# A change to a kernel

A Trainium2 kernel in Tile. Each change is traced through the code before it is run; then its result is given, and at the end why.

## The inputs

From the reference program:

~~~python
kernel_name = 'mk_cond_resid_d1_seqx_r2_c37050'
_drawn_inputs = setup_inputs
def setup_inputs(seed: int=0):
    np.random.seed(seed)
    _w = jnp.asarray
    def _rec_inputs():
        import jax
        import jax.numpy as jnp
        _rk = jax.random.key(seed)
        x = 7.22e-05 + 1 * jax.random.normal(jax.random.fold_in(_rk, 1), (8, 512, 1024), jnp.float32)
        _lenS = 512 - jax.random.randint(jax.random.fold_in(_rk, 7), (8,), 0, max(1, 512 // 4) + 1, jnp.int32)
        _lenS2 = 512 - jax.random.randint(jax.random.fold_in(_rk, 8), (8,), 0, max(1, 512 // 4) + 1, jnp.int32)
        cond_2048 = jax.random.bernoulli(jax.random.fold_in(_rk, 11), 0.5063, (8, 1024)).astype(jnp.float32)
        return (x, cond_2048)
    x, cond_2048 = _rec_inputs()
    def _L0_cond_setup():
        import jax, jax.numpy as jnp
        import numpy as np
        NH = 8
        NEG = -1e+30
        key = jax.random.key(seed)
        k1, k2, k3, k4 = jax.random.split(key, 4)
        B, D, T = (4, 512, 1024)
        x = jax.random.normal(k1, (B, D, T), dtype=jnp.float32)
        mask = jax.random.randint(k2, (B, T), 0, 2).astype(jnp.float32)
        lim = float(np.sqrt(6.0 / (D + D)))
        Wq = jax.random.uniform(k3, (D, D), dtype=jnp.float32, minval=-lim, maxval=lim)
        Wo = jax.random.uniform(k4, (D, D), dtype=jnp.float32, minval=-lim, maxval=lim)
        return {'x': x, 'mask': mask, 'Wq': Wq, 'Wo': Wo}
    _L0_cond_all = _L0_cond_setup()
    _L0_cond_in = {k: v for k, v in _L0_cond_all.items() if k in ('Wq', 'Wo')}
    del _L0_cond_all
    return {'x': x, 'cond_2048': cond_2048, 'L0_cond_Wq': _L0_cond_in['Wq'], 'L0_cond_Wo': _L0_cond_in['Wo']}
def setup_inputs(seed=0):
    import zlib
    import numpy as np
    out = dict(_drawn_inputs(seed))
    spreads = {}
    factors = {}
    for name, (base, spread) in spreads.items():
        noise = np.random.default_rng([zlib.crc32(name.encode()), seed]).standard_normal(out[name].shape)
        drawn = base * np.exp(spread * noise) if base else spread * noise
        out[name] = jnp.asarray(drawn.astype(out[name].dtype))
    for name, factor in factors.items():
        out[name] = (out[name] * factor).astype(out[name].dtype)
    return out
~~~

## The kernel

This version passes the check below. Parts that the changes do not touch are left out, as marked.

~~~python
import math
from collections import defaultdict, deque
from contextlib import ExitStack
import concourse.bass as bass
import concourse.tile as tile
from concourse import mybir
from concourse.masks import make_identity
from concourse._compat import with_exitstack
F32 = mybir.dt.float32
I32 = mybir.dt.int32
BF16 = mybir.dt.bfloat16
AF = mybir.ActivationFunctionType
ALU = mybir.AluOpType
AX = mybir.AxisListType
PSUM = bass.MemoryType.PSUM
DRAM = bass.MemoryType.DRAM
NH = 8
NEG = -1e30
BIG = 3.0e38
Q = 32
SHORT = 536
LONG = 576
TINY = 1e-26
@with_exitstack
def attention_of_all_tokens(ctx, tc, x, mask, out, ident, wqT, woT):
    nc = tc.nc
    B, D, T = x.shape
    P = 128
    DK = D // NH
    SCALE = 1.0 / math.sqrt(DK)
    ND = D // P
    NT = T // P
    NB = 512
    NN = T // NB
    G = NB // P
    A = P // Q
    sb = ctx.enter_context(tc.tile_pool(name="gsb", bufs=2))
    ps = ctx.enter_context(tc.tile_pool(name="gps", bufs=2, space=PSUM))
    dr = ctx.enter_context(tc.tile_pool(name="gdr", bufs=2, space=DRAM))
    def bank(name):
        return ps.tile([P, NB], F32, tag="t", name=name, bufs=4)
    xs, cqs, ncs, npens = {}, {}, {}, {}
    def load_batch(b):
        xs[b] = []
        for c in range(ND):
            xt = sb.tile([P, T], F32, tag="x", name=f"x_{b}_{c}", bufs=ND)
            nc.sync.dma_start(xt, x[b, c * P : (c + 1) * P, :])
            xs[b].append(xt)
    def load_mask(b):
        cq = sb.tile([P, NT], F32, tag="cq", name=f"cq_{b}")
        with nc.allow_non_contiguous_dma(reason="a column of the mask"):
            nc.sync.dma_start(cq, mask[b].rearrange("(t p) -> p t", p=P))
        n = sb.tile([P, NB], F32, tag="nc", name=f"nc_{b}")
# ... lines 54 to 59 left out
        npen = sb.tile([P, T], F32, tag="npen", name=f"npen_{b}")
# ... lines 61 to 64 left out
    def prep_tasks(b, pr):
        nm = f"{b}_{pr}"
        qT = sb.tile([P, T], F32, tag="qT", name=f"qT_{nm}", bufs=1)
        def project(n):
# ... lines 69 to 81 left out
            for h in range(2):
                rows = slice(h * DK, (h + 1) * DK)
                q2 = sb.tile([P, T], F32, tag="q2", name=f"q2_{nm}_{h}", bufs=3)
# ... lines 85 to 87 left out
                k2 = sb.tile([P, NB], F32, tag="k2", name=f"k2_{nm}_{h}", bufs=3)
                nc.gpsimd.tensor_tensor(k2, q2[:, 0:NB], ncs[b], ALU.mult)
                q2s[b, pr, h], k2s[b, pr, h] = q2, k2
        def values():
            v = sb.tile([P, T], F32, tag="v", name=f"v_{nm}", bufs=1)
            nc.vector.transpose(
                v.rearrange("p (j b) -> p b j", j=Q), qT.rearrange("p (b j) -> p b j", j=Q)
            )
            vds[b, pr] = dr.tile([P, T], F32, tag="vd", name=f"vd_{nm}", bufs=3)
            nc.sync.dma_start(vds[b, pr], v)
        return [lambda n=n: project(n) for n in range(NN)] + [values]
    vds = {}
    def spread(b, pr, h):
        if (b, pr) not in vds:
            return
        v4 = sb.tile([P, DK, T // Q], F32, tag="v4", name=f"v4_{b}_{pr}_{h}", bufs=2)
        for a in range(A):
            nc.sync.dma_start(
                v4[a * Q : (a + 1) * Q, :, :].rearrange("i (d j) b -> i d (j b)", d=2),
                vds[b, pr][h * DK : (h + 1) * DK, :].rearrange("(d i) n -> i d n", i=Q),
            )
        v4s[b, pr, h] = v4
    es, rs, sums, ris, tes, rbs, cTs, avs = {}, {}, {}, {}, {}, {}, {}, {}
    def scores(u):
# ... lines 112 to 114 left out
        s = ps.tile([P, T], F32, tag="s", name=f"s_{nm}")
# ... lines 116 to 124 left out
        if c == 0:
            sums[b, pr, h] = sb.tile([P, NT], F32, tag="sum", name=f"sum_{nm}")
            rs[b, pr, h] = sb.tile([P, T // Q, NT, Q], F32, tag="r", name=f"r_{nm}")
        e = sb.tile([P, T], F32, tag="e", name=f"e_{nm}", bufs=3)
        least = sb.tile([P, 1], F32, tag="least", name=f"least_{nm}", bufs=4)
# ... lines 130 to 136 left out
    def turn(u):
        b, pr, h, c = u
        nc.vector.transpose(
            rs[b, pr, h][:, :, c, :], es.pop(u).rearrange("p (b j) -> p b j", j=Q)
        )
    def invert(head):
        ris[head] = sb.tile([P, NT], F32, tag="ri", name="ri_%d_%d_%d" % head)
        nc.vector.reciprocal(ris[head], sums.pop(head))
    def shares(head):
# ... lines 146 to 148 left out
        pt = bank(f"pr_{nm}")
        nc.tensor.transpose(pt[:NT, :P], ri, ident)
        rt = sb.tile([NT, P], F32, tag="rt", name=f"rt_{nm}")
        nc.scalar.copy(rt, pt[:NT, :P])
        row = dr.tile([NT, P], F32, tag="row", name=f"row_{nm}")
        nc.sync.dma_start(row, rt)
        if h == 0:
            rbs[b, pr] = sb.tile([P, T], F32, tag="rb", name=f"rb_{nm}", bufs=1)
# ... lines 157 to 160 left out
    def attend(head, part):
# ... lines 162 to 166 left out
        av = avs[head]
# ... lines 168 to 180 left out
        rows = slice(h * DK, (h + 1) * DK)
        if h == 0:
            tes[b, pr] = [
                sb.tile([P, NT, A, Q], F32, tag=f"te{m}", name=f"te{m}_{nm}", bufs=1)
                for m in range(2)
            ]
            cTs[b, pr] = [
                sb.tile([P, NB], F32, tag="cT", name=f"cT_{nm}_{n}", bufs=10) for n in range(NN)
# ... lines 189 to 208 left out
    def output(b, ec, n):
        nm = f"{b}_{ec}_{n}"
        cols = slice(n * NB, (n + 1) * NB)
        xr = sb.tile([P, NB], F32, tag="xr", name=f"xr_{nm}")
# ... lines 213 to 222 left out
        o = sb.tile([P, NB], F32, tag="o", name=f"o_{nm}")
# ... lines 224 to 226 left out
    order = [(b, pr) for b in range(B) for pr in range(ND)]
    heads = [(b, pr, h) for b, pr in order for h in range(2)]
    preps, outs = deque(), deque()
    with tc.manual_schedule():
# ... lines 231 to 236 left out
        last = None
        for i in range(len(heads) + 1):
            head = heads[i] if i < len(heads) else None
            before = heads[i - 1] if i else None
            if head:
# ... lines 242 to 246 left out
                elif pr == ND - 2 and b + 1 < B:
                    load_batch(b + 1)
                    load_mask(b + 1)
            for s in range(NT // 2):
                for c in (2 * s, 2 * s + 1):
                    if head:
                        scores((*head, c))
                    if last:
                        turn(last)
                        if last[3] == NT - 1:
                            invert(last[:3])
                    last = (*head, c) if head else None
                if s in (1, 2) and before:
                    attend(before, s - 1)
                    if s == 2 and order.index(before[:2]) + 1 < len(order):
                        spread(*order[order.index(before[:2]) + 1], before[2])
                if s in (0, 3):
                    if preps:
# ... lines 265 to 271 left out
def attention_of_kept_tokens(ctx, tc, x, mask, wq, wo, out, ident, wqT, woT, verdict, flag):
    nc = tc.nc
    B, D, T = x.shape
    P = 128
    DK = D // NH
    SCALE = 1.0 / math.sqrt(DK)
    ND = D // P
    NT = T // P
    NB = 512
    NN = T // NB
    A = P // Q
    NQ = 4
    G16 = D // Q
    TQ = T // A
    KQ = TQ // Q
    XB = 4
    GB = 6
    OB = 4
    WARM = 5
    NC = -(-LONG // P)
    LAST = NC - 1
    LP = LAST * P
    W = NC * P
    WQ = LP + DK
    R = LP + Q
    assert LP < SHORT <= LP + Q and LONG == LP + DK and DK == P // 2
    NK = KH = END = 0
    sizes, places, slots = [], [], []
    heads = [slice(h * DK, (h + 1) * DK) for h in range(2)]
    def fit_to(n):
        nonlocal NK, KH, END
        NK, KH, END = n, n // 2, n - LP
        assert 0 < END <= Q
        sizes[:] = [P] * LAST + [Q]
        places[:] = [slice(Q + c * P, Q + (c + 1) * P) for c in range(LAST)] + [slice(0, Q)]
        slots[:] = [slice(c * P, (c + 1) * P) for c in range(LAST)] + [slice(NK - Q, NK)]
    sb = ctx.enter_context(tc.tile_pool(name="fsb", bufs=2))
    ps = ctx.enter_context(tc.tile_pool(name="fps", bufs=2, space=PSUM))
    dr = ctx.enter_context(tc.tile_pool(name="fdr", bufs=2, space=DRAM))
    keep = ctx.enter_context(tc.tile_pool(name="keep", bufs=1))
    within = keep.tile([P, Q], F32, name="within")
    key = keep.tile([P, NC], F32, name="key")
    kept = keep.tile([P, B], F32, name="kept")
    origin = keep.tile([P, NT], I32, name="origin")
    block_origin = keep.tile([P, B, KQ], I32, name="block_origin")
    pads = keep.tile([P, B, NC], F32, name="pads")
    pens = keep.tile([P, B, NC], F32, name="pens")
    blanks = keep.tile([P, B, NC], F32, name="blanks")
    low = keep.tile([P, 2, LAST], F32, name="low")
    lowest = keep.tile([P, Q], F32, name="lowest")
    sums = [keep.tile([P, 2, NC], F32, name=f"sums_{i}") for i in range(2)]
    ris = [keep.tile([P, Q], F32, name=f"ris_{i}") for i in range(2)]
    turned = keep.tile([B * A, KQ, B * A], F32, name="turned")
    tick = keep.tile([1, 1], F32, name="tick")
    mark_of = keep.tile([1, 1], F32, name="mark_of")
    seen = {}
    ranks = dr.tile([B * A, TQ], F32, name="ranks", bufs=1)
    first_ranks = dr.tile([A, TQ], F32, name="first_ranks", bufs=1)
    rows_of_x = [dr.tile([T + 1, D], F32, name=f"xd_{b}", bufs=1) for b in range(B)]
    def bank(name, tag="t"):
        return ps.tile([P, NB], F32, tag=tag, name=name, bufs=2)
    weights = {}
    xs, xbars, xins, xcs, searches = {}, {}, {}, {}, {}
    stores = [[], []]
    homes_of_x = [keep.tile([P, G16, TQ], F32, name=f"x_{i}") for i in range(XB)]
    for b in range(B):
        xs[b] = homes_of_x[b % XB]
    def by_quarter(t, a):
        return t.rearrange("(g f) (a n) -> a f g n", f=Q, a=A)[a]
    def load_half(b, r):
        cols = slice(r * TQ // 2, (r + 1) * TQ // 2)
        for a in range(A):
            nc.sync.dma_start(
                xs[b][a * Q : (a + 1) * Q, :, cols], by_quarter(x[b], a)[:, :, cols]
            )
    def turn(b, i):
        n = TQ // NQ
        xt = sb.tile([P, n // Q, D], F32, tag="xt", name=f"xt_{b}_{i}", bufs=2)
        nc.vector.transpose(
            xt.rearrange("p k (g f) -> p k g f", f=Q),
            xs[b][:, :, i * n : (i + 1) * n].rearrange("p g (k t) -> p k g t", t=Q),
        )
        def store():
            to = rows_of_x[b][:T, :].rearrange("(p k) c -> p k c", p=P)
            nc.sync.dma_start(to[:, i * n // Q : (i + 1) * n // Q, :], xt)
        stores[1].append(store)
    first = homes_of_x[XB - 1].rearrange("p (d r) n -> p d (r n)", d=ND)
    def load_first():
        for r in range(2):
            cols = slice(r * T // 2, (r + 1) * T // 2)
            for d in range(ND):
                nc.sync.dma_start(first[:, d, cols], x[0, d * P : (d + 1) * P, cols])
    def turn_first():
        for a in range(A):
            tag, bufs = ("e", 4) if a > 1 else ("xt", 2)
            xt = sb.tile([P, 2, D], F32, tag=tag, name=f"xt_0_{a}", bufs=bufs)
            for r in range(2):
                pt = bank(f"x_{a}_{r}", ("t", "av")[r])
                at = a * TQ + r * P
                for d in range(ND):
                    nc.tensor.transpose(
                        pt[:, d * P : (d + 1) * P], first[:, d, at : at + P], ident
                    )
                (nc.scalar.copy, nc.vector.tensor_copy)[r](xt[:, r, :], pt)
                nc.sync.dma_start(rows_of_x[0][at : at + P, :], xt[:, r, :])
    def add_first(d):
        if d == 0:
            xbars[0] = sb.tile([P, ND], F32, tag="xbar", name="xbar_0")
        nc.vector.tensor_reduce(xbars[0][:, d : d + 1], first[:, d, :], axis=AX.X, op=ALU.add)
    def end_rows(b):
        nc.gpsimd.dma_start(rows_of_x[b][T : T + 1, :], seen["zero"])
    def add_features(b, i):
        if i == 0:
            xbars[b] = sb.tile([P, G16], F32, tag="xbar", name=f"xbar_{b}")
        cols = slice(i * ND, (i + 1) * ND)
        nc.vector.tensor_reduce(xbars[b][:, cols], xs[b][:, cols, :], axis=AX.X, op=ALU.add)
    def place_ranks(b):
        rank = sb.tile([P, T], F32, tag="rank", name=f"rank_{b}", bufs=1)
        found = sb.tile([P, NC], F32, tag="found", name=f"found_{b}")
        if b:
            source = sb.tile([P, NC], I32, tag="source", name=f"source_{b}")
        else:
            source = keep.tile([P, NC], I32, name="source_0")
        searches[b] = rank, found, source
    def load_ranks(b, queue=None):
        place_ranks(b)
        of = ranks[b * A : (b + 1) * A, :] if b else first_ranks
        (queue or nc.sync).dma_start(
            searches[b][0], of.rearrange("a n -> (a n)").partition_broadcast(P)
        )
    def search(b, i, by_sign=False):
        rank, found, source = searches[b]
        junk = sb.tile([P, T], BF16, tag="junk", name=f"junk_{b}_{i}", bufs=1)
        col = slice(i, i + 1)
        n = T - i * P
        if by_sign:
# ... lines 408 to 423 left out
    def hold(at):
        if at:
            pair, c = at
            e = es[pair, c]
            nc.gpsimd.tensor_copy(tick, e[0:1, 0, 0, 0:1] if c < LAST else e[0:1, 0, 0:1])
    def gather(b, i, at=None):
# ... lines 430 to 433 left out
        xin = sb.tile([P, D], F32, tag="xin", name=f"xin_{b}_{i}", bufs=NC)
# ... lines 435 to 441 left out
    def place_tokens(b):
        if b not in xcs:
            xcs[b] = sb.tile([P, ND, NK + 1], F32, tag="xc", name=f"xc_{b}", bufs=2)
# ... lines 445 to 449 left out
        pt = bank(f"xc_{b}_{i}", tag)
# ... lines 451 to 460 left out
    def put_mean(b):
        place_tokens(b)
        if b == 0:
            nc.vector.tensor_scalar(xcs[b][:, :, NK], xbars[0], 1.0 / T, None, ALU.mult)
            return
        pm = bank(f"mean_{b}")
        for q in range(A):
            nc.tensor.matmul(
                pm[q * Q : (q + 1) * Q, :ND], within, xbars[b][:, q::A], start=True, stop=True
            )
        nc.vector.tensor_scalar(xcs[b][:, :, NK], pm[:, :ND], 1.0 / T, None, ALU.mult)
    qTs, qms, vs, tops, biases, shares = {}, {}, {}, {}, {}, {}
    def project(pair, hf, late=False):
        b, pr = pair
        nm = f"{b}_{pr}"
        if hf == 0:
            qTs[pair] = sb.tile([P, WQ], F32, tag="qT", name=f"qT_{nm}", bufs=2)
# ... lines 478 to 491 left out
    def copy_queries(pair, hf, pq):
        qT, nm = qTs[pair], "%d_%d" % pair
        note(nc.scalar.copy(qT[:, hf * KH : (hf + 1) * KH], pq[:, :KH]))
        if hf == 1:
            nc.scalar.copy(
                qT[:, NK:WQ], pq[:, KH - (WQ - NK) : KH]
            )
            qms[pair] = sb.tile([P, 1], F32, tag="qm", name=f"qm_{nm}", bufs=4)
            nc.vector.tensor_copy(qms[pair], pq[:, KH : KH + 1])
    pqs, ended = {}, {}
    def sweep(pair, k):
        b, pr = pair
        nm = f"{b}_{pr}"
        if k == 0:
            qTs[pair] = sb.tile([P, WQ], F32, tag="qT", name=f"qT_{nm}", bufs=2)
            pqs[pair] = [bank(f"pq_{nm}_{hf}") for hf in range(2)]
        for d in range(ND):
            for r in range(2):
# ... lines 510 to 512 left out
                for h in range(2):
# ... lines 514 to 521 left out
                    if k == 1 and ended:
                        tc.add_manual_dep(mm.ins, ended.pop("by"), behind, reason="other row tiles' banks")
        if k:
            finish_queries(pair, pqs.pop(pair))
    def finish_queries(pair, pq):
        qT = qTs[pair]
        for hf in range(2):
            note(nc.scalar.copy(qT[:, hf * KH : (hf + 1) * KH], pq[hf][:, :KH]))
        nc.scalar.copy(
            qT[:, NK:WQ], pq[1][:, KH - (WQ - NK) : KH]
        )
        qms[pair] = sb.tile([P, 1], F32, tag="qm", name="qm_%d_%d" % pair, bufs=4)
        nc.vector.tensor_copy(qms[pair], pq[1][:, KH : KH + 1])
    def turn_values(pair, by=None):
        nm = "%d_%d" % pair
        qT = qTs[pair]
        v = vs[pair] = sb.tile([P, NC, P], F32, tag="v", name=f"v_{nm}", bufs=2)
# ... lines 539 to 553 left out
    def square(pair):
        sq = sb.tile([P, NC, P], F32, tag="sq", name="sq_%d_%d" % pair, bufs=1)
        nc.scalar.activation(sq, vs[pair], AF.Square)
        return sq
    def top_of(pair, sq):
        nm = "%d_%d" % pair
        lengths = sb.tile([P, 2 * NC], F32, tag="len", name=f"len_{nm}")
        nc.vector.tensor_reduce(
            lengths,
            sq.rearrange("p c (h d) -> p (c h) d", h=2),
            axis=AX.X,
            op=ALU.add,
        )
        tops[pair] = sb.tile([P, 1], F32, tag="top", name=f"top_{nm}")
        nc.vector.tensor_reduce(tops[pair], lengths, axis=AX.X, op=ALU.max)
    def bias_of(pair, first=False):
# ... lines 570 to 573 left out
        else:
            pt = ps.tile([P, 2, NB], F32, tag="s", name=f"top_{nm}")
        top = tops.pop(pair)
        m = sb.tile([P, 1], F32, tag="m", name=f"m_{nm}")
# ... lines 578 to 592 left out
        biases[pair] = sb.tile([P, NC], F32, tag="bias", name=f"bias_{nm}")
        nc.vector.tensor_scalar(biases[pair], pens[:, b, :], m, None, ALU.add)
    def blank_share(pair):
        b, pr = pair
        nm = f"{b}_{pr}"
        share = sb.tile([P, NC], F32, tag="share", name=f"share_{nm}")
        nc.scalar.activation(share, biases[pair], AF.Exp)
        nc.vector.tensor_tensor(share, share, blanks[:, b, :], ALU.mult)
        nc.vector.tensor_tensor(share, pads[:, b, :], share, ALU.subtract)
        shares[pair] = share
# ... lines 603 to 605 left out
    def note(read):
        reader[0] = reader[0] or read.ins.name
    raw, latest = {}, {}
    def products(pair, c):
        qT, nm = qTs[pair], "%d_%d_%d" % (*pair, c)
        if c < LAST:
            s = [ps.tile([P, 2, NB], F32, tag="s", name=f"s_{nm}_{h}") for h in range(2)]
# ... lines 613 to 625 left out
        else:
            s = ps.tile([P, 2, NB], F32, tag="s", name=f"s_{nm}")
# ... lines 628 to 638 left out
    def scores(pair, c):
        if (pair, c) not in raw:
            products(pair, c)
        of = raw.pop((pair, c))
        nm = "%d_%d_%d" % (*pair, c)
        acc = sums[pair[1] % 2]
        if c < LAST:
            e = sb.tile([P, 2, 2, KH], F32, tag="e", name=f"e_{nm}", bufs=4)
        else:
            e = sb.tile([P, 2, KH], F32, tag="el", name=f"el_{nm}")
# ... lines 649 to 660 left out
    def weigh(pair, c, cross):
# ... lines 662 to 666 left out
        for r in range(2):
            rows = slice(r * DK, (r + 1) * DK)
            hf = r ^ cross
            for h in range(2):
# ... lines 671 to 677 left out
                if reader[1]:
                    tc.add_manual_dep(mm.ins, reader[1], behind, reason="other row tiles' banks")
                    reader[1] = None
    def weigh_behind(pair, before, c):
        cross = c in (2, 4)
        if c == 0 and not before:
            return
        reader[1], reader[0] = reader[0] or (c != 1 and pair and latest["by"]), None
        if c == 0:
            weigh(before, LAST - 1, cross)
            weigh(before, LAST, cross)
            return
        if c > 1:
            weigh(pair, c - 2, cross)
        weigh(pair, c - 1, cross)
    def place_contexts(pair):
        cTs[pair] = sb.tile([P, NK], F32, tag="cT", name="cT_%d_%d" % pair, bufs=2 * ND - 1)
        return cTs[pair]
    def end_values(pair):
        cT = place_contexts(pair)
        for hf, av in enumerate(avs.pop(pair)):
            read = nc.scalar.copy(cT[:, hf * KH : (hf + 1) * KH], av[:, :KH])
        ended["by"] = read.ins.name
    def end_values_last(pair):
        cT = place_contexts(pair)
        for hf, av in enumerate(avs.pop(pair)):
            cols = slice(hf * KH, (hf + 1) * KH)
            nc.vector.tensor_tensor(cT[:, cols], av[:, :KH], plain[pair][:, cols], ALU.mult)
        nc.vector.tensor_copy(cT[:, NK - 1 : NK], qms.pop(pair))
    def spread(pair, inv):
        rb = sb.tile([P, W], F32, tag="rb", name="rb_%d_%d" % pair)
        rbs[pair] = rb.rearrange("p (c a j) -> p a c j", a=A, j=Q)
        plain[pair] = rb
        for at, n in ((0, LAST), (LAST, 1)):
# ... lines 712 to 722 left out
    def inverses(pair):
        b, pr = pair
        acc, ri = sums[pr % 2], ris[pr % 2]
        nc.vector.tensor_tensor(
            acc, acc, shares.pop(pair).unsqueeze(1).to_broadcast([P, 2, NC]), ALU.add
        )
        inv = ri[:, : 2 * NC].rearrange("p (h c) -> p h c", h=2)
        nc.vector.tensor_scalar(inv[:, :, :LAST], acc[:, :, :LAST], TINY, None, ALU.max)
        nc.vector.reciprocal(inv[:, :, :LAST], inv[:, :, :LAST])
        nc.vector.tensor_copy(inv[:, :, LAST], acc[:, :, LAST])
        return inv
    def keep_lowest(pair):
        acc = sums[pair[1] % 2]
        nc.vector.tensor_tensor(low, low, acc[:, :, :LAST], ALU.min)
    def invert(pair):
# ... lines 738 to 740 left out
        rt = sb.tile([P, Q], F32, tag="rt", name=f"rt_{b}_{pr}")
        nc.vector.transpose(rt, ri)
        keep_lowest(pair)
        row = dr.tile([P, Q], F32, tag="row", name=f"row_{b}_{pr}")
        nc.sync.dma_start(row, rt)
        rb = sb.tile([P, A, NC * Q], F32, tag="rb", name=f"rb_{b}_{pr}")
        for h in range(2):
            part = row.rearrange("(a q) j -> a (q j)", a=A)[:, h * NC * Q : (h + 1) * NC * Q]
            nc.sync.dma_start(rb[h * DK : (h + 1) * DK], part.partition_broadcast(DK))
        rbs[pair] = rb.rearrange("p a (c j) -> p a c j", j=Q)
    def sum_last(pair):
        rb = rbs[pair]
        end = rb[:, 0, LAST, :]
        nc.vector.tensor_tensor(end, end, rb[:, A // 2, LAST, :], ALU.add)
        nc.vector.tensor_tensor(lowest, lowest, end, ALU.min)
        nc.vector.tensor_scalar(end, end, TINY, None, ALU.max)
        nc.vector.reciprocal(end, end)
    def contexts(pair):
        sum_last(pair)
        cT, rb = cTs[pair], rbs.pop(pair)
        full = cT[:, :LP].rearrange("p (c a j) -> p a c j", a=A, j=Q)
        nc.vector.tensor_tensor(full, full, rb[:, :, :LAST, :], ALU.mult)
        nc.vector.tensor_tensor(cT[:, LP:], cT[:, LP:], rb[:, 0, LAST, :END], ALU.mult)
        nc.vector.tensor_copy(cT[:, NK - 1 : NK], qms.pop(pair))
    ods, gs = {}, {}
    def place_outputs(b):
        if b not in ods:
            ods[b] = dr.tile([R, D], F32, tag="od", name=f"od_{b}")
        return ods[b]
    def output(b, i, ahead=False):
        n = sizes[i]
        parts = P // n
        w = D // parts
        po = bank(f"po_{b}_{i}")
        for pr in range(ND):
            for j in range(parts):
                nc.tensor.matmul(
                    po[j * n : (j + 1) * n, :w],
# ... lines 779 to 784 left out
        oc = sb.tile([P, D], F32, tag="oc", name=f"oc_{b}_{i}", bufs=OB)
        made = nc.scalar.copy(oc[:, :w], po[:, :w])
        if not ahead:
            note(made)
        nc.gpsimd.dma_start(od[places[i], :].rearrange("n (j w) -> j n w", j=parts), oc[:, :w])
    partials = {}
    def begin_output(b, i, tag="t"):
        n = sizes[i]
        parts = P // n
        w = D // parts
        if tag == "t":
            po = bank(f"pa_{b}_{i}")
        else:
            po = ps.tile([P, 2, NB], F32, tag=tag, name=f"pa_{b}_{i}")[:, 0, :]
        for pr in range(ND - 1):
            for j in range(parts):
                nc.tensor.matmul(
                    po[j * n : (j + 1) * n, :w],
                    cTs[b, pr][:, slots[i]],
                    woT[:, pr, j * w : (j + 1) * w],
                    start=(pr == 0),
                    stop=(pr == ND - 2),
                )
        pa = sb.tile([P, D], F32, tag="xin", name=f"pa_{b}_{i}", bufs=NC)
        note(nc.scalar.copy(pa[:, :w], po[:, :w]))
        partials[i] = pa
    def end_output(b, i, tag):
        n = sizes[i]
        parts = P // n
        w = D // parts
        od = place_outputs(b)
        po = bank(f"po_{b}_{i}", tag)
        for j in range(parts):
            nc.tensor.matmul(
                po[j * n : (j + 1) * n, :w],
                cTs[b, ND - 1][:, slots[i]],
                woT[:, ND - 1, j * w : (j + 1) * w],
                start=True,
                stop=True,
            )
        oc = sb.tile([P, D], F32, tag="oc", name=f"oc_{b}_{i}", bufs=OB)
        nc.vector.tensor_tensor(oc[:, :w], po[:, :w], partials[i][:, :w], ALU.add)
        nc.sync.dma_start(od[places[i], :].rearrange("n (j w) -> j n w", j=parts), oc[:, :w])
    def place_blocks():
        for a in range(A):
            nc.vector.tensor_copy(
                block_origin[a * Q : (a + 1) * Q, :, :],
                turned.rearrange("t k (b a) -> t b k a", a=A)[:, :, :, a],
            )
        by_chunk = turned[:, :, (B - 1) * A : B * A].rearrange("t (h k) a -> t k a h", h=2)
        for k in range(A):
            nc.vector.tensor_copy(
                origin[k * Q : (k + 1) * Q, :].rearrange("t (a h) -> t a h", h=2),
                by_chunk[:, k, :, :],
            )
    def fetch(b, i, at):
        hold(at)
        g = sb.tile([P, D], F32, tag="g", name=f"g_{b}_{i}", bufs=GB)
        nc.gpsimd.indirect_dma_start(
            out=g,
            out_offset=None,
            in_=ods[b],
            in_offset=bass.IndirectOffsetOnAxis(ap=block_origin[:, b, i : i + 1], axis=0),
        )
        gs[b, i] = g
    def finish_block(b, i):
        whole = sb.tile([P, G16, Q], F32, tag="whole", name=f"whole_{b}_{i}", bufs=2)
        nc.vector.transpose(whole, gs.pop((b, i)).rearrange("p (g f) -> p g f", f=Q))
        part = xs[b][:, :, i * Q : (i + 1) * Q]
        nc.gpsimd.tensor_tensor(part, whole, part, ALU.add)
        n = KQ // 2
        if (i + 1) % n == 0:
            cols = slice((i + 1 - n) * Q, (i + 1) * Q)
            def store():
                for a in range(A):
                    nc.sync.dma_start(
                        by_quarter(out[b], a)[:, :, cols], xs[b][a * Q : (a + 1) * Q, :, cols]
                    )
            stores[0].append(store)
    def load_last():
        xs[B] = homes_of_x[B % XB].rearrange("p (d r) n -> p d (r n)", d=ND)
        for d in range(ND):
            nc.sync.dma_start(xs[B][:, d, :], x[B - 1, d * P : (d + 1) * P, :])
    def fetch_last(b, of):
        for i in of:
            tag, bufs = ("xin", NC) if i < NT - GB else ("g", GB)
            g = sb.tile([P, D], F32, tag=tag, name=f"g_{b}_{i}", bufs=bufs)
            rows = min(R, Q + (i // 2 + 1) * TQ)
            nc.gpsimd.indirect_dma_start(
                out=g,
                out_offset=None,
                in_=ods[b][:rows, :],
                in_offset=bass.IndirectOffsetOnAxis(ap=origin[:, i : i + 1], axis=0),
            )
            gs[b, i] = g
    def finish_tokens(b, i):
        xr = xs[B][:, :, i * P : (i + 1) * P]
        pt = bank(f"o_{b}_{i}", ("t", "av")[i % 2])
        for d in range(ND):
            cols = slice(d * P, (d + 1) * P)
            nc.tensor.transpose(pt[:, cols], gs[b, i][:, cols], ident)
        nc.vector.tensor_tensor(xr, pt.rearrange("p (d t) -> p d t", d=ND), xr, ALU.add)
        if i in (3, 5, 7):
            cols = slice((0 if i == 3 else i - 1) * P, (i + 1) * P)
            nc.sync.dma_start(
                out[b, :, cols].rearrange("(d p) t -> p d t", p=P), xs[B][:, :, cols]
            )
    def issue_stores():
        for store in stores[1]:
            store()
        stores[1] = stores[0]
        stores[0] = []
    pairs = [(b, pr) for b in range(B) for pr in range(ND)]
    def place_row(nm, e):
        weights[nm, e] = sb.tile([P, D], F32, tag="g", name=f"{nm}_{e}", bufs=GB)
    def load_row(w, nm, e):
        if (nm, e) not in weights:
            place_row(nm, e)
        nc.sync.dma_start(weights[nm, e], w[e * P : (e + 1) * P, :])
    def load_wo():
        for e in range(ND):
            load_row(wo, "wo", e)
    def turn_weights(wT, nm, d):
        pt = bank(f"{nm}_t{d}")
        for e in range(ND):
            nc.tensor.transpose(
                pt[:, e * P : (e + 1) * P], weights[nm, e][:, d * P : (d + 1) * P], ident
            )
        note(nc.scalar.copy(wT[:, d, :], pt))
    def turn_row(wT, nm, e):
        pt = bank(f"{nm}_r{e}")
        for d in range(ND):
            cols = slice(d * P, (d + 1) * P)
            nc.tensor.transpose(pt[:, cols], weights[nm, e][:, cols], ident)
        note(nc.scalar.copy(wT[:, :, e * P : (e + 1) * P], pt.rearrange("p (d f) -> p d f", d=ND)))
    def early():
        BA = B * A
        mrow = keep.tile([BA, TQ], F32, name="mrow")
        nc.sync.dma_start(mrow, mask.rearrange("b (a n) -> (b a) n", a=A))
        load_first()
        make_identity(nc, ident)
        ones = keep.tile([BA, P], F32, name="ones")
        nc.gpsimd.memset(ones, 1.0)
        upto = sb.tile([P, 3, TQ], F32, tag="e", name="upto", bufs=4)
        order = upto[:, 2, :]
        plainly = sb.tile([P, 2, TQ], F32, tag="g", name="plainly", bufs=GB)
        at = keep.tile([P, 2], F32, name="at")
        at_first = keep.tile([P, 2], F32, name="at_first")
        fold = keep.tile([P, 1], F32, name="fold")
        before = keep.tile([BA, B, A], F32, name="before")
        same = keep.tile([BA, B], F32, name="same")
        def count(t, pattern, mult):
            nc.gpsimd.iota(
                t,
                pattern=pattern,
                base=0,
                channel_multiplier=mult,
                allow_small_or_imprecise_dtypes=True,
            )
        def where(t, src, pattern, op, base, mult):
            nc.gpsimd.affine_select(
                t, src, pattern=pattern, compare_op=op, fill=0.0, base=base, channel_multiplier=mult
            )
        count(order, [[1, TQ]], 0)
        count(at_first, [[P, 2]], 1)
        count(at, [[A, 2]], KQ)
        for k in range(A):
            nc.gpsimd.memset(fold[k * Q : (k + 1) * Q, :], float(k * (1 - KQ * Q)))
        where(same, ones[:, :B], [[-A, B]], ALU.is_ge, 0, 1)
        where(same, same, [[A, B]], ALU.is_ge, A - 1, -1)
        nc.gpsimd.tensor_copy(before, same.unsqueeze(2).to_broadcast([BA, B, A]))
        where(before, before, [[A, B], [1, A]], ALU.is_gt, 0, -1)
        count(key, [[P, NC]], 1)
        for ri in ris:
            nc.gpsimd.memset(ri, 1.0)
        for h in range(2):
            nc.vector.tensor_scalar(
                plainly[:, h, :], order, at_first[:, h : h + 1], None, ALU.is_ge
            )
        totals = keep.tile([BA, 2], F32, name="totals")
        spread = sb.tile([BA, 3, TQ], F32, tag="e", name="spread", bufs=4)
        odd = spread[:, 2, :]
        nc.vector.tensor_reduce(totals[:, 0:1], mrow, axis=AX.X, op=ALU.add)
        nc.vector.tensor_tensor(odd, mrow, mrow, ALU.mult)
        nc.vector.tensor_tensor(odd, odd, mrow, ALU.not_equal)
        nc.vector.tensor_reduce(totals[:, 1:2], odd, axis=AX.X, op=ALU.add)
        nc.vector.tensor_copy(spread[:, 0:2, :], totals.unsqueeze(2).to_broadcast([BA, 2, TQ]))
        nc.vector.tensor_scalar(at, at, fold, None, ALU.add)
        for h in range(2):
            nc.vector.tensor_scalar(upto[:, h, :], order, at[:, h : h + 1], None, ALU.is_ge)
        pt = bank("mcol_t")
# ... lines 976 to 979 left out
        mcol = keep.tile([P, 2 * BA], F32, name="mcol")
        nc.scalar.copy(mcol, pt[:, : 2 * BA])
        def rank_rows(nm, n, by, tag="t"):
# ... lines 983 to 1000 left out
        first_rank = keep.tile([A, TQ], F32, name="first_rank_row")
# ... lines 1002 to 1008 left out
        most = keep.tile([P, 2], F32, name="most")
        nc.vector.tensor_scalar(most[:, 1:2], pk[:, B : B + 1], float(T), None, ALU.mult)
        nc.vector.tensor_scalar(key[DK:P, LAST:NC], key[DK:P, LAST:NC], float(-DK), None, ALU.add)
        seen["between"] = keep.tile([P, NC], F32, name="between")
        nc.vector.tensor_scalar(seen["between"], key, 0.5, None, ALU.add)
        nc.vector.tensor_reduce(most[:, 0:1], kept, axis=AX.X, op=ALU.max)
        nc.vector.tensor_tensor(most[:, 0:1], most[:, 0:1], most[:, 1:2], ALU.add)
        nc.vector.tensor_scalar(verdict, most[:, 0:1], float(2 * T), None, ALU.min)
        nc.vector.tensor_reduce(
            within, ident.rearrange("p (a f) -> p f a", a=A), axis=AX.X, op=ALU.add
        )
        seen["zero"] = sb.tile([1, D], F32, tag="oc", name="zero", bufs=OB)
        nc.gpsimd.memset(seen["zero"], 0.0)
        end_rows(0)
        turn_first()
        pr = rank_rows("rank_t", BA, upto)
        rank = keep.tile([BA, TQ], F32, name="rank_row")
        nc.scalar.copy(rank, pr[:BA, :TQ])
        nc.scalar.copy(
            rank[:A, :].rearrange("p (t k) -> p k t", k=KQ),
            first_rank.rearrange("p (k t) -> p k t", k=KQ),
        )
        nc.gpsimd.dma_start(ranks, rank)
        seen["mrow"], seen["rank"] = mrow, rank
        for e in range(2):
            load_row(wq, "wq", e)
# ... lines 1035 to 1037 left out
        for b in range(B):
            nc.vector.tensor_scalar(pads[:, b, :], key, kept[:, b : b + 1], None, ALU.is_ge)
        nc.vector.tensor_scalar(pens, pads, NEG, None, ALU.mult)
        for i in range(NC):
            if i < ND:
                add_first(i)
            search(0, i, True)
        warm(WARM)
        turn_row(wqT, "wq", 0)
    def mark(nm, copy=None):
        pt = bank(f"mark_{nm}")
        nc.tensor.matmul(
            pt[heads[0], 0:1], ident[heads[0], heads[0]], ident[heads[0], 0:1], start=True, stop=True
        )
        note((copy or nc.vector.tensor_copy)(mark_of, pt[0:1, 0:1]))
    def warm(n, w=4):
        pt = bank("warm")[:, : w * P].rearrange("p (d f) -> p d f", d=w)
        for i in range(n):
            nc.tensor.matmul(
                pt, ident, ident.unsqueeze(1).to_broadcast([P, w, P]), start=True, stop=True
            )
    def count_blanks():
        for c in range(LAST):
            nc.vector.tensor_scalar(blanks[:, :, c], kept, -1.0, float(NK), ALU.mult, ALU.add)
        nc.vector.tensor_scalar(
            blanks[:DK, :, LAST], kept[:DK, :], -1.0, float(KH), ALU.mult, ALU.add
        )
        nc.vector.tensor_scalar(blanks[:DK, :, LAST], blanks[:DK, :, LAST], 0.0, None, ALU.max)
        nc.vector.tensor_scalar(
            blanks[DK:P, :, LAST], kept[DK:P, :], -1.0, float(NK), ALU.mult, ALU.add
        )
        nc.vector.tensor_scalar(
            blanks[DK:P, :, LAST], blanks[DK:P, :, LAST], float(KH), None, ALU.min
        )
    def place_all():
        mrow, rank = seen["mrow"], seen["rank"]
        homes = sb.tile([B * A, 2, TQ], F32, tag="oc", name="homes", bufs=OB)
        home, wrap = homes[:, 0, :], homes[:, 1, :]
        seen["home"] = home
        nc.vector.tensor_scalar(home, rank, float(-NK), None, ALU.add)
        nc.vector.tensor_tensor(
            home.rearrange("p (t k) -> p t k", k=KQ),
            home.rearrange("p (t k) -> p t k", k=KQ),
            mrow.rearrange("p (k t) -> p t k", k=KQ),
            ALU.mult,
        )
        nc.vector.tensor_scalar(home, home, float(NK - 1 + Q), None, ALU.add)
        nc.vector.tensor_scalar(wrap, home, float(R), float(-NK), ALU.is_ge, ALU.mult)
        nc.vector.tensor_tensor(home, home, wrap, ALU.add)
    def turn_places():
        nc.vector.transpose(turned, seen["home"].rearrange("p (t k) -> p k t", k=KQ))
    def plan():
        todo = defaultdict(list)
        held = {}
        def put(b, pr, c, task, *args, rank=0):
            todo[b, pr, c].append((rank, task, args))
        def squares(pair):
            held[pair] = square(pair)
        for p, (b, pr) in enumerate(pairs[:-1]):
            ahead = pairs[p + 1]
            if p:
                put(b, pr, 1, sweep, ahead, 1, rank=5)
            put(b, pr, 2, turn_values, ahead, rank=5)
            early = pr in (1, 2) or not b and pr < 3
            put(b, pr, 2 if early else 3, squares, ahead, rank=7.9 if early else 5)
            put(b, pr, 3, lambda pair: top_of(pair, held.pop(pair)), ahead, rank=0 if early else 7.9)
            put(b, pr, 4, bias_of, ahead, rank=-1 if 0 < b < B - 1 else 6.4)
            put(b, pr, 4, blank_share, ahead, rank=6.5)
        for n in range(1, B):
            b = n - 2
            if n == 1:
# ... lines 1109 to 1113 left out
                turned = [(0, 2, 2), (0, 2, 2), (0, 2, 3), (0, 2, 4), (0, 2, 4)]
            else:
                put(b, 1, 3, load_ranks, n)
                put(b, 2, 0, load_half, n, 0)
# ... lines 1118 to 1127 left out
            def rank_in(slot):
                return 4 if slot[2] == 1 else 8
            for i in range(NQ):
                put(*turns[i], turn, n, i, rank=rank_in(turns[i]))
                put(*feats[i], add_features, n, i, rank=rank_in(feats[i]))
            for i in range(NC):
                put(*finds[i], search, n, i, rank=rank_in(finds[i]))
                put(*takes[i], gather, n, i, (takes[i][:2], takes[i][2]), rank=2)
                by = nc.scalar.copy if turned[i] == (0, 2, 3) else None
                put(*turned[i], collect, n, i, "t", by, rank=5.5 if i in (0, 2) else 6.5)
            put(*mean, put_mean, n, rank=5.5)
        for b in range(B - 1):
            nxt = b + 1
            if b < B - 2:
# ... lines 1142 to 1150 left out
                ends = [(nxt + 1, *at) for at in ends]
            else:
                put(nxt, 0, 4, output, b, 0, rank=6)
                put(nxt, 1, 2, output, b, LAST, rank=6)
                put(nxt, 1, 3, output, b, 1, rank=6)
                put(nxt, 1, 4, output, b, 2, rank=6)
                put(nxt, 1, 4, output, b, 3, rank=6.2)
                slots = [(2, 0), (2, 1), (2, 2), (2, 2), (2, 3), (2, 3), (2, 4), (2, 4)]
                ends = [(2, 3), (2, 4), (2, 4), (3, 1), (3, 1), (3, 1), (3, 2), (3, 2)]
                slots = [(nxt, *at) for at in slots]
                ends = [(nxt, *at) for at in ends]
            for i in range(NT):
                put(*slots[i], fetch, b, i, (slots[i][:2], slots[i][2]), rank=3)
            for i, at in enumerate(ends):
                put(*at, finish_block, b, i, rank=8)
        last = B - 1
        put(last, 1, 3, load_last)
        for i, j in enumerate((0, 1, LAST)):
            put(last, 3, 2 + i, begin_output, last, j, rank=7)
        for d in range(ND):
            put(0, 3, 3 + d // 2, turn_weights, woT, "wo", d, rank=7)
        for at in ((0, 0), (0, 1), (last, 0)):
            put(*at, 3, mark, "%d_%d" % at, nc.scalar.copy if at == (0, 1) else None, rank=6)
        put(0, 2, 1, load_wo)
        for r in range(2):
            put(1, r, 1, load_half, 0, r, rank=8)
        for e in (2, 3):
            put(0, 0, e - 1, turn_row, wqT, "wq", e, rank=4)
        put(0, 1, 0, place_all, rank=8)
        put(0, 1, 0, turn_places, rank=8.1)
        put(0, 2, 0, place_blocks, rank=8)
        return todo
    def late(n):
# ... lines 1184 to 1192 left out
        for e in range(2, ND):
            place_row("wq", e)
        nc.gpsimd.tensor_copy(weights["wq", 2][:, 0:1], xins[0][LAST - 1][:, 0:1])
        for e in range(2, ND):
            load_row(wq, "wq", e)
# ... lines 1198 to 1200 left out
        copies = (nc.scalar.copy, nc.vector.tensor_copy)
        warm(3)
        for i in range(NC):
            collect(0, i, ("t", "av")[i % 2], copies[i % 2])
            if i < 2:
                warm(1, 2)
            if i * P + sizes[i] >= KH > i * P:
                project(pairs[0], 0)
        put_mean(0)
# ... lines 1210 to 1221 left out
        inv = None
        for p, pair in enumerate(pairs):
            b, pr = pair
            before = pairs[p - 1] if p else None
            final = p + 1 == len(pairs)
            for c in range(NC):
                scores(pair, c)
                if c == 0 and before and not final:
                    sweep(pairs[p + 1], 0)
                tasks = sorted(todo[b, pr, c], key=lambda t: t[0])
                for rank, task, args in tasks:
                    if rank < 0:
                        task(*args)
                weigh_behind(pair, before, c)
                if c == 0 and before:
                    end_values(before)
                    if final:
                        inv = inverses(before)
                    else:
                        invert(before)
                for rank, task, args in tasks:
# ... lines 1243 to 1258 left out
                issue_stores()
        last = pairs[-1]
        weigh_behind(None, last, 0)
        inv = inverses(last)
        spread(last, inv)
        begin_output(B - 1, LAST - 1, "s")
        issue_stores()
        issue_stores()
        sum_last(last)
        end_values_last(last)
        for j, i in enumerate((LAST, 0, 1)):
            end_output(B - 1, i, ("t", "av")[j % 2])
        fetch_last(B - 1, range(2))
        begin_output(B - 1, LAST - 2, "s")
        for j, i in enumerate((LAST - 1, LAST - 2)):
            end_output(B - 1, i, ("av", "t")[j])
        fetch_last(B - 1, range(2, NT))
        warm(2)
        keep_lowest(last)
        worst = sb.tile([P, 2], F32, tag="worst", name="worst")
        nc.vector.tensor_reduce(
            worst[:, 0:1], low.rearrange("p h c -> p (h c)"), axis=AX.X, op=ALU.min
        )
        nc.vector.tensor_reduce(worst[:, 1:2], lowest, axis=AX.X, op=ALU.min)
        nc.vector.tensor_tensor(worst[:, 0:1], worst[:, 0:1], worst[:, 1:2], ALU.min)
        pt = bank("worst_t")
        nc.tensor.transpose(pt[:1, :P], worst[:, 0:1], ident)
        one = sb.tile([1, 1], F32, tag="one", name="one")
        nc.vector.tensor_reduce(one, pt[:1, :P], axis=AX.X, op=ALU.min)
        nc.vector.tensor_scalar(one, one, TINY, None, ALU.is_lt)
        nc.vector.tensor_copy(flag, one)
        for i in range(NT):
            finish_tokens(B - 1, i)
            if i < NT - 1:
                warm(1, 2)
    return early, late
@with_exitstack
def turn_all_weights(ctx, tc, weights, ident):
    nc = tc.nc
    P, ND, D = weights[0][1].shape
    sb = ctx.enter_context(tc.tile_pool(name="wsb", bufs=2 * ND))
    ps = ctx.enter_context(tc.tile_pool(name="wps", bufs=2, space=PSUM))
    for k, (w, wT) in enumerate(weights):
        rows = []
        for e in range(ND):
            t = sb.tile([P, D], F32, tag="w", name=f"w_{k}_{e}")
            nc.sync.dma_start(t, w[e * P : (e + 1) * P, :])
            rows.append(t)
        for d in range(ND):
            pt = ps.tile([P, D], F32, tag="wt", name=f"wt_{k}_{d}")
            for e in range(ND):
                nc.tensor.transpose(
                    pt[:, e * P : (e + 1) * P], rows[e][:, d * P : (d + 1) * P], ident
                )
            nc.scalar.copy(wT[:, d, :], pt)
# ... lines 1314 to 1322 left out
):
    nc = tc.nc
    B, D, T = x.shape
    P = 128
    ND = D // P
    const = ctx.enter_context(tc.tile_pool(name="const", bufs=1))
    ident = const.tile([P, P], F32, name="ident")
    wqT = const.tile([P, ND, D], F32, name="wqT")
    woT = const.tile([P, ND, D], F32, name="woT")
    verdict = const.tile([P, 1], I32, name="verdict")
    flag = const.tile([1, 1], I32, name="flag")
# ... lines 1334 to 1347 left out
_INS = ['x', 'cond_2048', 'L0_cond_Wq', 'L0_cond_Wo']
_OUTS = [((8, 512, 1024), 'float32')]
def kernel(**inputs):
# ... lines 1351 to 1357 left out
    for name in _INS:
        a = _np.ascontiguousarray(inputs[name])
        arrays[f"in_{name}_dram"] = a
        args.append(nc.dram_tensor(f"in_{name}_dram", a.shape, _mybir.dt.from_np(a.dtype), kind="ExternalInput").ap())
    for i, (shape, dtype) in enumerate(_OUTS):
        dt = _mybir.dt.from_np(_np.dtype(dtype))
        args.append(nc.dram_tensor(f"out_{i}_dram", shape, dt, kind="ExternalOutput").ap())
# ... lines 1365 to 1370 left out
~~~

## The check

Each version is built for the chip and then run in the instruction-level simulator with its race detector on. The run must end, and the outputs must be finite and agree with the reference within bounds. A version can fail by a data race, a semaphore race, a deadlock, NaN or inf, wrong values, a read of memory that it has not written, or a refusal by the build. The simulator fills memory that was never written with NaN and refuses most reads of bytes that still belong to an earlier tile. Tile gives a tile its slot at its first write; tiles of one tag take their slots in the order in which the code first writes them, while other ready work may be reordered; a deadlock over slots is found when the kernel is built.

## Change 1, to the kernel above

~~~diff
--- before.py
+++ after.py
@@ -326,6 +326,7 @@
     mark_of = keep.tile([1, 1], F32, name="mark_of")
     seen = {}
     ranks = dr.tile([B * A, TQ], F32, name="ranks", bufs=1)
+    last_homes = dr.tile([1, TQ], F32, name="last_homes", bufs=1)
     first_ranks = dr.tile([A, TQ], F32, name="first_ranks", bufs=1)
     rows_of_x = [dr.tile([T + 1, D], F32, name=f"xd_{b}", bufs=1) for b in range(B)]
     def bank(name, tag="t"):
@@ -822,9 +823,56 @@
                 start=True,
                 stop=True,
             )
-        oc = sb.tile([P, D], F32, tag="oc", name=f"oc_{b}_{i}", bufs=OB)
+        tag, bufs = ("whole", 2) if i in (LAST, LAST - 2) else ("oc", OB)
+        oc = sb.tile([P, D], F32, tag=tag, name=f"oc_{b}_{i}", bufs=bufs)
         nc.vector.tensor_tensor(oc[:, :w], po[:, :w], partials[i][:, :w], ALU.add)
         nc.sync.dma_start(od[places[i], :].rearrange("n (j w) -> j n w", j=parts), oc[:, :w])
+        ocs[i] = oc
+    ocs, chosen = {}, {}
+    def load_homes():
+        seen["homes"] = sb.tile([P, TQ], F32, tag="rank", name="last_homes", bufs=1)
+        nc.sync.dma_start(
+            seen["homes"], last_homes.rearrange("a n -> (a n)").partition_broadcast(P)
+        )
+    def choose(i):
+        free = homes_of_x[(B - 1) % XB].rearrange("p g n -> p (g n)")
+        n = sizes[i]
+        parts = P // n
+        of = chosen[i] = free[:, i * TQ : (i + parts) * TQ].rearrange("p (j n) -> p j n", j=parts)
+        if parts > 1:
+            nc.gpsimd.memset(of, 0.0)
+        for a in range(parts):
+            rows = slice(a * n, (a + 1) * n)
+            nc.vector.tensor_scalar(
+                of[rows, a, :].rearrange("p (k t) -> p k t", k=KQ),
+                seen["homes"][rows, :].rearrange("p (t k) -> p k t", k=KQ),
+                key[rows, i % LAST : i % LAST + 1],
+                float(-a * n if i == LAST else Q),
+                ALU.subtract,
+                ALU.is_equal,
+            )
+    def deal_quarter(b, ds):
+        xr = xs[B][:, ds, T - TQ :]
+        pt = bank(f"dealt_{ds.start}", ("t", "av")[ds.start % 4 // 2])
+        order = (LAST, 0, 1, LAST - 1, LAST - 2)
+        for d in range(ds.start, ds.stop):
+            at = pt[:, (d - ds.start) * TQ : (d - ds.start + 1) * TQ]
+            for i in order:
+                j = d if i == LAST else 0
+                cols = slice(0, P) if i == LAST else slice(d * P, (d + 1) * P)
+                nc.tensor.matmul(
+                    at,
+                    ocs[i][:, cols],
+                    chosen[i][:, j, :],
+                    start=(i == order[0]),
+                    stop=(i == order[-1]),
+                )
+        nc.vector.tensor_tensor(xr, pt.rearrange("p (d t) -> p d t", t=TQ), xr, ALU.add)
+    def store_quarter(b, a):
+        cols = slice(a * TQ, (a + 1) * TQ)
+        nc.sync.dma_start(
+            out[b, :, cols].rearrange("(d p) t -> p d t", p=P), xs[B][:, :, cols]
+        )
     def place_blocks():
         for a in range(A):
             nc.vector.tensor_copy(
@@ -884,11 +932,8 @@
             cols = slice(d * P, (d + 1) * P)
             nc.tensor.transpose(pt[:, cols], gs[b, i][:, cols], ident)
         nc.vector.tensor_tensor(xr, pt.rearrange("p (d t) -> p d t", d=ND), xr, ALU.add)
-        if i in (3, 5, 7):
-            cols = slice((0 if i == 3 else i - 1) * P, (i + 1) * P)
-            nc.sync.dma_start(
-                out[b, :, cols].rearrange("(d p) t -> p d t", p=P), xs[B][:, :, cols]
-            )
+        if i % 2:
+            store_quarter(b, i // 2)
     def issue_stores():
         for store in stores[1]:
             store()
@@ -1086,6 +1131,7 @@
         nc.vector.tensor_tensor(home, home, wrap, ALU.add)
     def turn_places():
         nc.vector.transpose(turned, seen["home"].rearrange("p (t k) -> p k t", k=KQ))
+        nc.sync.dma_start(last_homes, seen["home"][B * A - 1 : B * A, :])
     def plan():
         todo = defaultdict(list)
         held = {}
@@ -1165,6 +1211,9 @@
                 put(*at, finish_block, b, i, rank=8)
         last = B - 1
         put(last, 1, 3, load_last)
+        put(last, 1, 0, load_homes)
+        for i, at in enumerate(((2, 3), (2, 4), (3, 0), (3, 1), (3, 2))):
+            put(last, *at, choose, i, rank=9)
         for i, j in enumerate((0, 1, LAST)):
             put(last, 3, 2 + i, begin_output, last, j, rank=7)
         for d in range(ND):
@@ -1272,8 +1321,8 @@
         begin_output(B - 1, LAST - 2, "s")
         for j, i in enumerate((LAST - 1, LAST - 2)):
             end_output(B - 1, i, ("av", "t")[j])
-        fetch_last(B - 1, range(2, NT))
-        warm(2)
+        fetch_last(B - 1, range(2, NT - 2))
+        deal_quarter(B - 1, slice(0, 2))
         keep_lowest(last)
         worst = sb.tile([P, 2], F32, tag="worst", name="worst")
         nc.vector.tensor_reduce(
@@ -1287,10 +1336,10 @@
         nc.vector.tensor_reduce(one, pt[:1, :P], axis=AX.X, op=ALU.min)
         nc.vector.tensor_scalar(one, one, TINY, None, ALU.is_lt)
         nc.vector.tensor_copy(flag, one)
-        for i in range(NT):
+        deal_quarter(B - 1, slice(2, ND))
+        store_quarter(B - 1, A - 1)
+        for i in range(NT - 2):
             finish_tokens(B - 1, i)
-            if i < NT - 1:
-                warm(1, 2)
     return early, late
 @with_exitstack
 def turn_all_weights(ctx, tc, weights, ident):
~~~

### Trace

1. The hunks in order.
   - `last_homes`: a new DRAM tile [1, 256], tag of its own, bufs 1.
   - `end_output`: `oc` goes to tag "whole" for i in (4, 2) and otherwise stays in "oc"; each tile is kept in `ocs`.
   - `load_homes`: a broadcast DMA into an SBUF tile of tag "rank".
   - `choose`: writes one-hot matrices into `homes_of_x[3]`.
   - `deal_quarter`: matmuls into banks "t" and "av", then an add into `xs[B]`.
   - `store_quarter`: the store of a 256-token quarter. `finish_tokens` now stores at odd i.
   - `turn_places`: one more DMA, row 31 of `home` to DRAM.
   - `plan`: adds `load_homes` at (7,1,0) and `choose` at (7,2,3)…(7,3,2), rank 9.
   - Tail: fetches 2..5 only, two `deal_quarter` calls, `finish_tokens` 0..5, and the warm-ups go.

2. Constants. D=512, T=1024, B=8, so ND=4, NT=8, TQ=256, KQ=8, NC=5, LAST=4, LP=512, R=544, XB=4, GB=6, OB=4. `sizes` is 128 four times, then 32.

3. Is row 31 of `home` the right quarter? `mrow` is loaded by "b (a n) -> (b a) n", so row 31 is batch 7, a=3, tokens 768..1023. `place_all` writes the whole `home` at (0,1,0) rank 8, and `turn_places` follows at 8.1. The DMA reads a written, tracked tile. The "oc" slot is released only after this read.

4. Does the token order match? `home` views its columns as "(t k)" against `mrow` as "(k t)", so token k*32+t sits at column t*8+k. `choose` reads `homes` as "(t k) -> k t" and writes `of` as "(k t) -> k t". Token 33 (k=1, t=1) is read at column 9 and written at column 33, so the two orders agree.

5. The values. A full chunk i tests `homes - key[:, i] == 32`, with key = i*128+p, so home = 32+i*128+p. That is `places[i]`. For LAST the index `i % LAST` is 0, so key = p; the test is home - p == -a*32, giving home = p-32a, rows 0..31 of `places[LAST]`. The later edit of `key` touches only column LAST, which is not read here. A dropped token has home NK-1+32; with NK of 536 that is 567 ≥ 544, wrapped to 31, the mean's row. Slots 504..511 live in both chunk 3 and LAST, but unwrapped homes for them are 536..543, so only chunk 3 matches. Each token has exactly one hit.

6. The LAST layout. In `end_output`, parts=4 and w=128: `oc` rows j*32.. hold features j*128... `deal_quarter` uses columns 0..127 and `chosen[LAST][:, d, :]`, whose nonzeros lie in rows d*32..d*32+31 because `of[rows, a, :]` has a=d. The other rows are zero by `nc.gpsimd.memset(of, 0.0)`. That memset precedes the four vector writes, and Tile tracks the overlap. Columns beyond w in that `oc` were never written; are they read? `cols = slice(0, P)` for LAST, so no.

7. Is `homes_of_x[3]` free? It is 16*256 = 4096 columns. `choose` uses 0..1023 for i=0..3 and 1024..2047 for LAST, inside the tile. Its last owner is batch 7's quarter layout, read by `turn` and `add_features`. Projection of pair (7,0) starts with `sweep` at (6,3,0), so the gathered tokens and mean must exist earlier. `finish_block` runs only for b<7, and the final batch's residual is in `homes_of_x[0]` by `load_last`. The writes at (7,2,3) and later come after all uses.

8. The "rank" slot, bufs 1. The tile for batch 7 is last used by its searches; their places are partly left out, but they precede gathers that precede (6,3,0). `load_homes` comes at (7,1,0), before the first `choose` at (7,2,3). No later rank tile exists in that stream. The tile [P,256] fits a slot sized for [P,1024]. SBUF gains no new tag.

9. Slots for `oc`. The tail calls run LAST (whole), 0, 1 (oc), 3 (oc), 2 (whole). Two whole tiles for bufs 2 and three oc tiles for OB 4 stay live until both deals. Earlier whole tiles come from `finish_block(6, i)`, ending at (7,3,2); earlier oc tiles from `output(6, ..)` by (7,1,4). Could an allocation wait on a tile freed only afterwards? No: every prior holder's reader stands earlier in the code. "whole" tiles are [P,16,32] = 512 floats, equal to [P,512].

10. The "xin" and "g" tiles. Partials and `fetch_last` keep their order; "g" now needs four tiles instead of six. `finish_tokens` runs over 0..5, and `gs` exists for exactly 0..5. Stores at i=1,3,5 cover quarters 0, 1, 2; `store_quarter(B - 1, 3)` covers the rest, after both deals. Output coverage is complete, without overlap.

11. PSUM. First deal: d=0,1 into columns 0..255 and 256..511 of a "t" bank (0%4//2=0); second: d=2,3 in "av" (2%4//2=1). Within a bank the second group's `start` comes after the first group has finished. The Trainium skill's PSUM page says such a start clears the bank's written bits and not the data, so the finished group survives. Does the order 4,0,1,3,2 start and stop once? Start is at LAST, stop at 2: five matmuls each. Operands are 128 rows by 128, moving 256 columns, all fp32 in SBUF, output within one bank. The full array is used, so no different row tiles share the bank.

12. Operands elsewhere. `choose` is a VectorE instruction with one tensor and one pointer scalar, both on `rows`, output on the same quadrant; no two tensor inputs differ in quadrant. The add reads one PSUM tensor and one SBUF tensor. GpSimd touches only SBUF. Zero times an unused row: `oc` rows of pad slots are finite where printed, since inverses are clamped by `TINY`; projection lines are partly left out.

13. The removed `warm` calls only fed a scratch bank that nothing reads, so no wait others need leaves with them. The DRAM tile and the SBUF tile both carry the name "last_homes". The same sharing already appears with `top_{nm}` across an SBUF and a PSUM pool; for DRAM and SBUF no printed line settles it. `seen`, `ocs`, `chosen` are refilled in each call of `late`. The lines that run tasks by rank are partly left out; rank 9 sorts after 8, and a cap there is not shown.

14. Weighing. No fault is met on the printed lines. The riskiest new access is `choose` overwriting `homes_of_x[3]`; it closes because batch 7 is projected from (6,3,0) on and its residual is read from `homes_of_x[0]`. What remains open is the unseen rank handling and the repeated name. The forecast is that the version passes.

Verdict before the run: it passes the check (chance of passing: 83 in 100).

### Result

The version passed the check. It also gave the right result on a Trainium2 chip.

## Why change 1 passed

A near version deadlocked:

~~~text
DeadlockException: Deadlock detected!
Tile oc_7_3_8707 (needed by I-8708, InstTensorTensor from kernel.py::827) is waiting for a slot of tag 'oc' of pool 'fsb' (bufs=4); all of that tag's slots are held by oc_7_0_8683, oc_7_1_8688, oc_7_4_8678, zero_186.
If the tiles on a line above must be live at the same time, raise bufs= for their tag or give some of them another tag.
  line 1411, in kernel: with _tile.TileContext(nc) as tc:
~~~

From that version to this one:

~~~diff
--- before.py
+++ after.py
@@ -824,5 +824,6 @@
                 stop=True,
             )
-        oc = sb.tile([P, D], F32, tag="oc", name=f"oc_{b}_{i}", bufs=OB)
+        tag, bufs = ("whole", 2) if i in (LAST, LAST - 2) else ("oc", OB)
+        oc = sb.tile([P, D], F32, tag=tag, name=f"oc_{b}_{i}", bufs=bufs)
         nc.vector.tensor_tensor(oc[:, :w], po[:, :w], partials[i][:, :w], ALU.add)
         nc.sync.dma_start(od[places[i], :].rearrange("n (j w) -> j n w", j=parts), oc[:, :w])
@@ -836,10 +837,13 @@
     def choose(i):
         free = homes_of_x[(B - 1) % XB].rearrange("p g n -> p (g n)")
-        chosen[i] = free[:, i * TQ : (i + 1) * TQ]
         n = sizes[i]
-        for a in range(P // n):
+        parts = P // n
+        of = chosen[i] = free[:, i * TQ : (i + parts) * TQ].rearrange("p (j n) -> p j n", j=parts)
+        if parts > 1:
+            nc.gpsimd.memset(of, 0.0)
+        for a in range(parts):
             rows = slice(a * n, (a + 1) * n)
             nc.vector.tensor_scalar(
-                chosen[i][rows, :].rearrange("p (k t) -> p k t", k=KQ),
+                of[rows, a, :].rearrange("p (k t) -> p k t", k=KQ),
                 seen["homes"][rows, :].rearrange("p (t k) -> p k t", k=KQ),
                 key[rows, i % LAST : i % LAST + 1],
@@ -855,11 +859,10 @@
             at = pt[:, (d - ds.start) * TQ : (d - ds.start + 1) * TQ]
             for i in order:
-                n = sizes[i]
-                rows = slice(d * n, (d + 1) * n) if i == LAST else slice(0, P)
+                j = d if i == LAST else 0
                 cols = slice(0, P) if i == LAST else slice(d * P, (d + 1) * P)
                 nc.tensor.matmul(
                     at,
-                    ocs[i][rows, cols],
-                    chosen[i][rows, :],
+                    ocs[i][:, cols],
+                    chosen[i][:, j, :],
                     start=(i == order[0]),
                     stop=(i == order[-1]),
~~~

The tightest place is the pair of slot tags that hold the five `oc` tiles. `deal_quarter` reads `ocs[i]` for all five indices, so none is free before the second deal, where the old code let each go after its store to `od`.

The near version put all five in "oc". Its message lists the four slots as held by oc_7_0, oc_7_1, oc_7_4 and `zero_186`, while oc_7_3 waits. The three `oc` tiles would be released only by deals that also need `ocs[3]`, so the build finds the cycle. The fourth holder is the tile from `seen["zero"] = sb.tile([1, D], F32, tag="oc", name="zero", bufs=OB)`. Why it is still held likely lies with `end_rows`, in lines left out.

The line that closes it is `tag, bufs = ("whole", 2) if i in (LAST, LAST - 2) else ("oc", OB)`. It leaves zero plus oc_7_0, oc_7_1 and oc_7_3 in "oc", exactly 4 of 4, and oc_7_4 plus oc_7_2 in "whole", exactly 2 of 2. The last `finish_block` tiles in "whole" are read before that. The rule comes from the message: tiles live together must fit their tag's `bufs`. The near version's 32-row matmuls were also replaced; their effect was not run.

The trace in hindsight. Step 9 decided it, but it credited a spare "oc" slot that does not exist. Its "three oc tiles for OB 4" omits `zero_186`, so 4 of 4 are taken. Its "every prior holder's reader stands earlier in the code" does not show that the slots are free: the message still lists zero as a holder at the tail. Step 13's "`seen`, `ocs`, `chosen` are refilled in each call of `late`" is wrong for `seen["zero"]`, which the printed lines set only in `early`. The result settles step 13's doubts: the repeated name `last_homes` builds, and rank 9 tasks run. Steps 8, 12 and 13 rested partly on left-out lines. The one-hot values, token order, PSUM groups and output coverage recount correctly.

To carry over. When a change makes later code read tiles that used to be freed after one store, count every tile live at once in each tag, including a long-lived one such as `zero` placed there far earlier, against `bufs`.
